# Reordering of the bias-row step and the first residual-bias add in the prologue of a fused cross-attention and MoE schedule

A Trainium2 kernel in raw Bass, reviewed for correctness before it was run.

## The reference

~~~python
import numpy as np
import jax
import jax.numpy as jnp
def _softmax(x, axis=-1):
    return jax.nn.softmax(x, axis=axis)
def _gelu(x):
    return jax.nn.gelu(x, approximate=True)
def _silu(x):
    return jax.nn.silu(x)
def _sigmoid(x):
    return jax.nn.sigmoid(x)
def _layernorm(x, axis=-1, eps=1e-05):
    m = jnp.mean(x, axis=axis, keepdims=True)
    v = jnp.var(x, axis=axis, keepdims=True)
    return (x - m) / jnp.sqrt(v + eps)
def _scatter_add(tgt, idx, src, axis=0):
    return tgt.at[idx].add(src)
def _segment_sum(src, seg, n):
    return jax.ops.segment_sum(src, seg, n)
kernel_name = 'mk_xattn_ffn_d1_seqx_r4_11aa29'
def setup_inputs(seed: int=0):
    np.random.seed(seed)
    _w = jnp.asarray
    def _rec_inputs():
        import jax
        import jax.numpy as jnp
        _rk = jax.random.key(seed)
        x = 2.818e-05 + 1 * jax.random.normal(jax.random.fold_in(_rk, 1), (8, 512, 256), jnp.float32)
        _lenS = 512 - jax.random.randint(jax.random.fold_in(_rk, 7), (8,), 0, max(1, 512 // 4) + 1, jnp.int32)
        _lenS2 = 512 - jax.random.randint(jax.random.fold_in(_rk, 8), (8,), 0, max(1, 512 // 4) + 1, jnp.int32)
        _ctx_2048P = jax.random.normal(jax.random.fold_in(_rk, 11), (8, 16, 512), jnp.float32)
        _ctx_2048c = jax.random.dirichlet(jax.random.fold_in(_rk, 511), 0.3 * jnp.ones((16,), jnp.float32), (8, 512))
        _ctx_2048t = jnp.einsum('bsk,bkd->bsd', _ctx_2048c, _ctx_2048P)
        _ctx_2048t = _ctx_2048t * jax.lax.rsqrt(jnp.mean(jnp.square(_ctx_2048t)) + 1e-12) * 0.953939
        ctx_2048 = -0.000125008 + 0.999885 * (_ctx_2048t + 0.3 * jax.random.normal(jax.random.fold_in(_rk, 611), (8, 512, 512), jnp.float32))
        _validS = jnp.arange(512)[None, :] < _lenS[:, None]
        _validS2 = jnp.arange(512)[None, :] < _lenS2[:, None]
        _causal = jnp.tril(jnp.ones((512, 512), dtype=bool))
        mask_BxS2_fk1 = jnp.where(jnp.broadcast_to(_validS2[:, :], (8, 512)), 1.0, 0.0).astype(jnp.float32)
        return (x, ctx_2048, mask_BxS2_fk1)
    x, ctx_2048, mask_BxS2_fk1 = _rec_inputs()
    def _L0_xattn_setup():
        import jax, jax.numpy as jnp
        import numpy as np
        B, S, T = (32, 128, 128)
        SRC_SIZE, TGT_SIZE, OUT_SIZE, NUM_HEAD = (512, 256, 256, 8)
        HEAD_DIM = OUT_SIZE // NUM_HEAD
        key = jax.random.key(seed)
        ks = jax.random.split(key, 12)
        src = jax.random.normal(ks[0], (B, S, SRC_SIZE), dtype=jnp.float32)
        tgt = jax.random.normal(ks[1], (B, T, TGT_SIZE), dtype=jnp.float32)
        src_mask = (jax.random.uniform(ks[2], (B, S)) > 0.3).astype(jnp.float32)
        src_mask = src_mask.at[:, 0].set(1.0)
        tgt_mask = (jax.random.uniform(ks[3], (B, T)) > 0.3).astype(jnp.float32)
        tgt_mask = tgt_mask.at[:, 0].set(1.0)
        def lin(k, out_f, in_f):
            return jax.random.normal(k, (out_f, in_f), dtype=jnp.float32) / np.sqrt(in_f)
        W_src = lin(ks[4], 2 * OUT_SIZE, SRC_SIZE)
        b_src = jnp.zeros((2 * OUT_SIZE,), jnp.float32)
        W_tgt = lin(ks[5], OUT_SIZE, TGT_SIZE)
        b_tgt = jnp.zeros((OUT_SIZE,), jnp.float32)
        W_out = lin(ks[6], OUT_SIZE, OUT_SIZE + TGT_SIZE)
        b_out = jnp.zeros((OUT_SIZE,), jnp.float32)
        return {'src': src, 'tgt': tgt, 'src_mask': src_mask, 'tgt_mask': tgt_mask, 'W_src': W_src, 'b_src': b_src, 'W_tgt': W_tgt, 'b_tgt': b_tgt, 'W_out': W_out, 'b_out': b_out}
    _L0_xattn_all = _L0_xattn_setup()
    _L0_xattn_in = {k: v for k, v in _L0_xattn_all.items() if k in ('W_src', 'b_src', 'W_tgt', 'b_tgt', 'W_out', 'b_out')}
    del _L0_xattn_all
    def _L0_ffn_setup():
        import jax, jax.numpy as jnp
        import numpy as np
        B, L, D = (4, 256, 256)
        E, H, K = (16, 128, 8)
        EPS = 1e-12
        def _l2norm(v, axis=-1):
            n = jnp.sqrt(jnp.sum(v * v, axis=axis, keepdims=True))
            return v / jnp.maximum(n, EPS)
        if __name__ == '__main__':
            out = reference(**setup_inputs())
            print(out.shape)
        key = jax.random.key(seed)
        ks = jax.random.split(key, 8)
        s = lambda fan_in: 1.0 / np.sqrt(fan_in)
        return {'x': jax.random.normal(ks[0], (B, L, D), jnp.float32), 'gate_w': jax.random.normal(ks[1], (E, D), jnp.float32) * s(D), 'w_gate': jax.random.normal(ks[2], (E, D, H), jnp.float32) * s(D), 'w_up': jax.random.normal(ks[3], (E, D, H), jnp.float32) * s(D), 'w_down': jax.random.normal(ks[4], (E, H, D), jnp.float32) * s(H), 'sw_gate': jax.random.normal(ks[5], (D, H), jnp.float32) * s(D), 'sw_up': jax.random.normal(ks[6], (D, H), jnp.float32) * s(D), 'sw_down': jax.random.normal(ks[7], (H, D), jnp.float32) * s(H)}
    _L0_ffn_all = _L0_ffn_setup()
    _L0_ffn_in = {k: v for k, v in _L0_ffn_all.items() if k in ('gate_w', 'w_gate', 'w_up', 'w_down', 'sw_gate', 'sw_up', 'sw_down')}
    del _L0_ffn_all
    return {'x': x, 'ctx_2048': ctx_2048, 'mask_BxS2_fk1': mask_BxS2_fk1, 'L0_xattn_W_src': _L0_xattn_in['W_src'], 'L0_xattn_b_src': _L0_xattn_in['b_src'], 'L0_xattn_W_tgt': _L0_xattn_in['W_tgt'], 'L0_xattn_b_tgt': _L0_xattn_in['b_tgt'], 'L0_xattn_W_out': _L0_xattn_in['W_out'], 'L0_xattn_b_out': _L0_xattn_in['b_out'], 'L0_ffn_gate_w': _L0_ffn_in['gate_w'], 'L0_ffn_w_gate': _L0_ffn_in['w_gate'], 'L0_ffn_w_up': _L0_ffn_in['w_up'], 'L0_ffn_w_down': _L0_ffn_in['w_down'], 'L0_ffn_sw_gate': _L0_ffn_in['sw_gate'], 'L0_ffn_sw_up': _L0_ffn_in['sw_up'], 'L0_ffn_sw_down': _L0_ffn_in['sw_down']}
def reference(x, ctx_2048, mask_BxS2_fk1, L0_xattn_W_src, L0_xattn_b_src, L0_xattn_W_tgt, L0_xattn_b_tgt, L0_xattn_W_out, L0_xattn_b_out, L0_ffn_gate_w, L0_ffn_w_gate, L0_ffn_w_up, L0_ffn_w_down, L0_ffn_sw_gate, L0_ffn_sw_up, L0_ffn_sw_down):
    import jax
    import jax.numpy as jnp
    def _L0_xattn_ref(src, tgt, src_mask, tgt_mask, W_src, b_src, W_tgt, b_tgt, W_out, b_out):
        import jax, jax.numpy as jnp
        import numpy as np
        B, S, T = (32, 128, 128)
        SRC_SIZE, TGT_SIZE, OUT_SIZE, NUM_HEAD = (512, 256, 256, 8)
        HEAD_DIM = OUT_SIZE // NUM_HEAD
        b, s, _ = src.shape
        t = tgt.shape[1]
        src_trans = jnp.einsum('bsf,of->bso', src, W_src) + b_src
        tgt_trans = jnp.einsum('btf,of->bto', tgt, W_tgt) + b_tgt
        src_trans = src_trans * src_mask[:, :, None]
        tgt_trans = tgt_trans * tgt_mask[:, :, None]
        src_key, src_val = jnp.split(src_trans, 2, axis=2)
        k = src_key.reshape(b, s, NUM_HEAD, HEAD_DIM)
        v = src_val.reshape(b, s, NUM_HEAD, HEAD_DIM)
        q = tgt_trans.reshape(b, t, NUM_HEAD, HEAD_DIM)
        scores = jnp.einsum('bthd,bshd->bhts', q, k) / np.sqrt(HEAD_DIM)
        scores = jnp.where(src_mask[:, None, None, :] == 0, -jnp.inf, scores)
        attn = jax.nn.softmax(scores, axis=-1)
        tgt_update = jnp.einsum('bhts,bshd->bthd', attn, v).reshape(b, t, OUT_SIZE)
        cat_tgt = jnp.concatenate([tgt, tgt_update], axis=2)
        return jnp.einsum('btf,of->bto', cat_tgt, W_out) + b_out
    def _L0_ffn_ref(x, gate_w, w_gate, w_up, w_down, sw_gate, sw_up, sw_down):
        import jax, jax.numpy as jnp
        import numpy as np
        B, L, D = (4, 256, 256)
        E, H, K = (16, 128, 8)
        EPS = 1e-12
        def _l2norm(v, axis=-1):
            n = jnp.sqrt(jnp.sum(v * v, axis=axis, keepdims=True))
            return v / jnp.maximum(n, EPS)
        if __name__ == '__main__':
            out = reference(**setup_inputs())
            print(out.shape)
        b, l, d = x.shape
        xf = x.reshape(-1, d)
        logits = _l2norm(xf) @ _l2norm(gate_w).T
        scores = jax.nn.sigmoid(logits)
        topk_scores, topk_idx = jax.lax.top_k(scores, K)
        topk_w = topk_scores / jnp.sum(topk_scores, axis=-1, keepdims=True)
        combine = jnp.sum(jax.nn.one_hot(topk_idx, E, dtype=xf.dtype) * topk_w[..., None], axis=1)
        g = jnp.einsum('nd,edh->neh', xf, w_gate)
        u = jnp.einsum('nd,edh->neh', xf, w_up)
        y = jnp.einsum('neh,ehd->ned', jax.nn.silu(g) * u, w_down)
        routed = jnp.einsum('ned,ne->nd', y, combine)
        shared = jax.nn.silu(xf @ sw_gate) * (xf @ sw_up) @ sw_down
        return (routed + shared).reshape(b, l, d)
    x = x + _L0_xattn_ref(ctx_2048, _layernorm(x, axis=-1), mask_BxS2_fk1, mask_BxS2_fk1, L0_xattn_W_src, L0_xattn_b_src, L0_xattn_W_tgt, L0_xattn_b_tgt, L0_xattn_W_out, L0_xattn_b_out)
    x = x + _L0_ffn_ref(_layernorm(x, axis=-1), L0_ffn_gate_w, L0_ffn_w_gate, L0_ffn_w_up, L0_ffn_w_down, L0_ffn_sw_gate, L0_ffn_sw_up, L0_ffn_sw_down)
    return x
_drawn_inputs = setup_inputs
def setup_inputs(seed=0):
    import zlib
    import numpy as np
    out = dict(_drawn_inputs(seed))
    spreads = {'L0_xattn_b_src': (0.0, 0.1), 'L0_xattn_b_tgt': (0.0, 0.457), 'L0_xattn_b_out': (0.0, 0.1)}
    factors = {}
    for name, (base, spread) in spreads.items():
        noise = np.random.default_rng([zlib.crc32(name.encode()), seed]).standard_normal(out[name].shape)
        drawn = base * np.exp(spread * noise) if base else spread * noise
        out[name] = jnp.asarray(drawn.astype(out[name].dtype))
    for name, factor in factors.items():
        out[name] = (out[name] * factor).astype(out[name].dtype)
    return out
~~~

## The kernel before

This version failed with a data race:

~~~text
RaceCondition: Single-core race (core 0)
READ(x1) without proper synchronization with prior op WRITE(x1) which is Pool instruction #16, but this READ is only synchronized with Pool instructions through #15.
Prior Instruction I-12214 :  PL TensorTensor out=[dt.float32@x1_set:[[8192, 128], [1, 1024]]] in=[dt.float32@x1_set:[[8192, 128], [1, 1024]], dt.float32@bo_rows_set:[[256, 128], [0, 4], [1, 256]]] op=AluOpType.add  update:S[x_bo]++1
Current Instruction I-9228 : DVE TensorTensor wait:S[x_bo]>=1 out=[dt.float32@x1_set:[[8192, 128], [1, 512]]] in=[dt.float32@ps2_set:[[512, 128], [1, 512]], dt.float32@x1_set:[[8192, 128], [1, 512]]] op=AluOpType.add  update:S[y_add]++1
~~~

Parts that the change does not touch are left out, as marked.

~~~python
from collections import Counter
from contextlib import ExitStack
import concourse.bass as bass
from concourse import mybir
F32 = mybir.dt.float32
F32R = mybir.dt.float32r
I32 = mybir.dt.int32
ALU = mybir.AluOpType
ACT = mybir.ActivationFunctionType
AX = mybir.AxisListType
B, S, D, F = 8, 512, 256, 512
HEADS, HD = 8, 32
E, H = 16, 128
NG = 2 * B
NU = 8 * NG
LN_EPS = 1e-5
L2_EPS = 1e-12
MASKED = -1e30
RSQRT_SEED = 0x5F3759DF
NB = 6
SLOTS = (0, 1, 2, 3, 4, 5, 0, 1, 4, 5, 2, 3, 0, 1, 4, 5)
NR = 3
NC = 4
NEARLY = 5
LAG = 2
NH = LAG + 1
N_LN1, N_LN2, N_GROWS, N_GATE = 24, 28, 18, 14
TODO = [(b, e) for b in range(B) for e in range(E + 1)]
def order():
    def chain(name, count, *key):
        return [(name, *key, i) for i in range(count)]
    out = []
    def run(c, k=None):
        k = len(c) if k is None else min(k, len(c))
        out.extend(c[:k])
        del c[:k]
    def pieces(g):
        if g >= NG:
            return []
        b, j = divmod(g, 2)
        own = [(0, [("q", g)]), (0.5, [("cut_q", g)]), (1.25, [("k", g)]),
               (1.5, [("cut_k", g), ("bias_row", g), ("stack", g, 0), ("stack", g, 1)] if g < 2 else
                [("cut_k", g), ("stack", g, 0), ("stack", g, 1)]),
               (3.5, [("stack", g, 2)]),
               (5.5, [("stack", g, 3)] if g < 2 else [("bias_row", g), ("stack", g, 3)]),
               (3, [("y", b, 0, j)]), (2, [("v", b, j)])]
        if j == 0:
            return [(0, [("mask_bias", b)]), *own]
        own.append((7.75, [("load_x", b + 2), ("load_mask", b + 2)] if b + 2 < B else []))
        if b + 1 < B:
            own += [((4.75, 5, 5.5, 6, 6.5, 7.5)[k], ahead(b + 1, k)) for k in range(6)]
        return own
    def ahead(b, part):
        if part >= 4:
            return [("turn_x", b, part - 4)]
        return [("ctx", b, part)] + ([("load_ctx", b + 1)] if part == 3 and b + 1 < B else [])
    def both_max(g, h, qs):
        return [("max", g, h, q) for q in qs]
    def ln1_of(b):
        return chain("ln1", N_LN1, b) + [("x_bo", b)]
    out.append(("first_loads",))
    out.append(("ones",))
    ln = chain("ln1", N_LN1, 0)
    run(ln, 8)
    out.append(("wt_hi",))
    out.extend(("ctx", 0, k) for k in range(4))
    out.append(("ws_hi",))
    run(ln)
    out += [("load_x", 2), ("load_ctx", 1), ("wt_lo",), ("mask_bias", 0), ("turn_x", 0, 0), ("turn_x", 0, 1),
            ("ws_lo",), ("wo",)]
    ln = ln1_of(1)
    run(ln, 6)
    out += [("q", 0), ("cut_q", 0)]
    run(ln, 10)
    out += [("k", 0), ("cut_k", 0), ("bias_row", 0), *[("stack", 0, h) for h in range(4)]]
    for half in range(2):
        out.append(("v", 0, half))
        run(ln, 6)
    out += [("bo",), ("x_bo", 0), *both_max(0, 0, range(4)), ("y", 0, 0, 0), *both_max(0, 1, range(4)), ("y", 0, 0, 1), ("shift", 0, 0)]
    run(ln)
    out += [*both_max(0, 2, range(4)), ("q", 1)]
    for n in range(2):
        out.append(("scores", n))
    out += [("k", 1), ("cut_q", 1), ("cut_k", 1), ("load_mask", 2), ("bias_row", 1), ("stack", 1, 0), ("stack", 1, 1),
            *both_max(0, 3, range(4)), ("shift", 0, 1), ("stack", 1, 2), ("stack", 1, 3)]
    for k in range(6):
        out += ahead(1, k)
    grows = chain("grows", N_GROWS)
    norm, gating = chain("ln2", N_LN2, 0), chain("gating", N_GATE, 0)
    for g in range(NG):
        b, j = divmod(g, 2)
        slots = {n / 4: [] for n in range(32)}
        if g + 1 < NG:
            when = [(t, n // 2, n % 2) for n, t in enumerate((0, 0.5, 1, 1.5, 2.5, 3.5, 4.5, 5.5))]
            if g == 0:
                when = [(min(t + 1, 7), h, p) for t, h, p in when]
            for at, h, p in when:
                slots[at] += both_max(g + 1, h, (2 * p, 2 * p + 1))
            slots[2.5 if g else 3.5].append(("shift", g + 1, 0))
            slots[7.5].append(("shift", g + 1, 1))
        if g + 2 < NG:
            for at, p in pieces(g + 2):
                slots[min(at + 2, 7.25) if g == 0 and at < 7.25 else at] += p
        if g > 0:
            slots[0.5].append(("turn_s", g - 1))
            slots[1.75] += [("turn_r", g - 1), ("cut_u", g - 1)]
        slots[0.25].append(("e_add", g, 0, 0))
        slots[1.25].append(("e_add", g, 0, 1))
        slots[3.75].append(("e_add", g, 1, 0))
        slots[5.25].append(("e_add", g, 1, 1))
        slots[4.75].append(("attend", g, 0))
        slots[7.25].append(("attend", g, 1))
        if j == 0 and b > 0:
            slots[5].append(("y", b - 1, 1, 0))
            slots[6].append(("y", b - 1, 1, 1))
        if g == NG - 2:
            slots[2.25].append(("second_starts",))
            slots[4].append(("early_w", 0))
            slots[6].append(("early_w", 1))
            for n in range(3, 8):
                slots[n + 0.75] += norm[:7]
                del norm[:7]
        if g == NG - 1:
            slots[0].append(("early_w", 2))
            slots[1].append(("turn_x2", 0, 0))
            slots[2].append(("turn_x2", 0, 1))
            slots[3].append(("early_w", 3))
            slots[4].append(("early_w", 4))
            slots[5.75] += gating[:1]
            slots[6] += gating[1:6]
            slots[6.75] += gating[6:11]
            slots[7.5] += gating[11:]
        c = grows if g == 1 else ln1_of(b + 2) if j == 0 and b + 2 < B else []
        for s in range(8):
            n = 8 * g + s
            out.extend(slots[s])
            if n + 2 < NU:
                out.append(("scores", n + 2))
            out.extend(slots[s + 0.25] + slots[s + 0.5] + slots[s + 0.75])
            run(c, 4)
        run(c)
    out += [("turn_s", NG - 1), ("turn_c", 0), ("turn_r", NG - 1), ("cut_u", NG - 1), ("y", B - 1, 1, 0),
            ("y", B - 1, 1, 1), ("first_ends",)]
    cb, split = 0, NEARLY
    turned = {0}
    tail = []
    def load_c(upto):
        nonlocal cb
        while cb < min(upto, B * E) and cb // E in turned:
            out.append(("load_c", cb))
            cb += 1
    load_c(NC)
    c = []
    for n in range(len(TODO) + LAG):
        b, e = TODO[min(n, len(TODO) - 1)]
        if n < len(TODO):
            if b == 0:
                while split < min(e + 3, E + 1):
                    out.append(("split_w", split))
                    split += 1
            load_c(b * E + min(e, E) + NC)
            out.append(("gate_up", n))
            if b + 1 < B:
                if e == 0:
                    c = chain("ln2", N_LN2, b + 1)
                if e < 10:
                    run(c, 3)
                if e == 10:
                    run(c)
                    out.append(("turn_x2", b + 1, 0))
                if e == 11:
                    out.append(("turn_x2", b + 1, 1))
                if e == 12:
                    c = chain("gating", N_GATE, b + 1)
                if 12 <= e < 15:
                    run(c, 6)
                if e == 15:
                    run(c)
                    out.append(("turn_c", b + 1))
                    turned.add(b + 1)
            if tail and e in (3, 4):
                out.append(("store", tail[0], e - 3))
                if e == 4:
                    tail.pop(0)
        if n >= LAG:
            out.append(("down", n - LAG))
            if TODO[n - LAG][1] == E:
                tail.append(TODO[n - LAG][0])
    out += [("store", B - 1, 0), ("store", B - 1, 1)]
    return out
ORDER = order()
COUNT = {}
_seen = Counter()
for _step in ORDER:
    _seen[_step[0]] += 1
    COUNT[_step] = _seen[_step[0]]
RING3 = [s for s in ORDER[:ORDER.index(("first_ends",))]
         if s[0] in ("q", "k", "v", "y", "max", "shift", "turn_x", "turn_s", "turn_r", "turn_x2", "turn_c", "bo")
         or s[0] == "attend" and s[2] == 1 or s in (("gating", 0, 0), ("grows", 0), ("grows", N_GROWS - 1))]
RING2 = [s for s in ORDER[ORDER.index(("first_ends",)):]
         if s[0] in ("turn_x2", "turn_c", "store") or (s[0] == "gating" and s[2] == 0)]
BANK = {s: i % 3 for i, s in enumerate(RING3)} | {s: i % 2 for i, s in enumerate(RING2)}
BANK_BEFORE = dict(zip(RING3[3:], RING3)) | dict(zip(RING2[2:], RING2))
class Waiter:
    def __init__(self, engine):
        self.engine, self.passed = engine, {}
    def wait_ge(self, sem, value):
        if self.passed.get(sem.name, 0) < value:
            self.passed[sem.name] = value
            self.engine.wait_ge(sem, value)
def hi3(ah, al, bh, bl):
    return [(ah, bh), (ah, bl), (al, bh)]
def f32(ap):
    return ap.bitcast(F32)
def build(nc, x, ctxT, mask, WsT, bs_k, bs_v, WtT, bt, WoT, bo, gate, wg, wu, wd, ident, out):
    cscr = nc.dram_tensor("combine_scratch", (B, E, S), F32, kind="Internal").ap()
    with ExitStack() as top:
        made = {}
        def sem(name):
            if name not in made:
                made[name] = top.enter_context(nc.semaphore(name))
            return made[name]
        P = [top.enter_context(nc.psum_tensor(f"ps{i}", [128, 512], F32)) for i in range(4)]
        STP = [top.enter_context(nc.psum_tensor(f"pst{i}", [128, 2, 512], F32)) for i in range(2)]
        GP = [P[0][:, :], P[1][:, :], STP[1][:, 0, :], STP[1][:, 1, :]]
        YP = STP[0]
        at_first_end = ORDER.index(("first_ends",))
        early_steps = set(ORDER[:at_first_end])
        def bank(step):
            return P[BANK[step] + (0 if step in early_steps else 2)][:, :]
        def maker(stack):
            return lambda name, shape, dt=F32: stack.enter_context(nc.sbuf_tensor(name, shape, dt))
        sb = maker(top)
        ID = sb("ident_sb", [128, 128])
        X1 = sb("x1", [128, 4 * B, D])
        GTh, GTl = sb("gth", [128, 2, E], F32R), sb("gtl", [128, 2, E], F32R)
        small = {(tag, n): sb(f"rs_{n}_{tag}", shape) for n in "ab"
                 for tag, shape in (("1", [128, 4]), ("2", [128, 8]), ("g", [E, 1]))}
        p1 = ExitStack()
        s1 = maker(p1)
        early_at = -(-nc.sbuf_base // 32) * 32
        CR = s1("ctx_raw", [128, 4, S])
        CH, CL = s1("ctx_h", [128, 4, S], F32R), s1("ctx_l", [128, 4, S], F32R)
        WSh, WSl = s1("wsrc_h", [128, 4, 512], F32R), s1("wsrc_l", [128, 4, 512], F32R)
        WTh, WTl = s1("wtgt_h", [128, 2, D], F32R), s1("wtgt_l", [128, 2, D], F32R)
        FB = s1("f_buf", [128, 2, S])
        PH = {n: s1(f"{n}_h", [128, S], F32R) for n in "qk"}
        PL = {n: s1(f"{n}_l", [128, S], F32R) for n in "qk"}
        XTh, XTl = s1("xt_h", [128, 2, S], F32R), s1("xt_l", [128, 2, S], F32R)
        XN = s1("xn", [128, 4, D])
        MB = s1("mask_rows", [128, 2, S])
        BVB, BO = s1("bv_cols", [128, 2, 128]), s1("bo_rows", [128, D])
        late_at = nc.sbuf_base
        WOh, WOl = s1("wout_h", [128, 4, D], F32R), s1("wout_l", [128, 4, D], F32R)
        QS, KS = s1("q_stack", [128, 2, 4, S], F32R), s1("k_stack", [128, 2, 4, S], F32R)
        VB = s1("v_buf", [128, 2, 4, HEADS, HD])
        EB = s1("e_buf", [128, NB, 2, S])
        ES = s1("e_sums", [128, 2, 2, S])
        UB, OS, SS = s1("u_buf", [128, S]), s1("o_sb", [128, S]), s1("sum_sb", [128, S])
        ON = s1("ones_sb", [128, 128])
        BK, BT, BV = s1("bk", [128, 2]), s1("bt", [128, 2]), s1("bv", [128, 2])
        shift_rows = s1("shift_rows", [97, 2, S], F32R)
        MR, NM = shift_rows[96:97, :, :], shift_rows[0:2, 0, :]
        MX = s1("mx", [128, 2, 4, 4])
        ST1, MV1, RS1 = s1("st1", [128, 4, 6]), s1("mv1", [128, 4, 2]), s1("rs1", [128, 4])
        VE1 = s1("ve1", [128, 4])
        RU = s1("ru", [128, 4, 4, 1])
        GW = s1("gate_sb", [E, D])
        GN, GR = s1("gate_n", [E, 1]), s1("gate_r", [E, 1])
        UTh, UTl = s1("ut_h", [128, 2, S], F32R), s1("ut_l", [128, 2, S], F32R)
        wt_raw = EB[:, 0, :, :].rearrange("p a b -> p (a b)")[:, 0:512].rearrange("p (k o) -> p k o", k=2)
        wo_raw = EB[:, 1, :, :].rearrange("p a b -> p (a b)").rearrange("p (k o) -> p k o", k=4)
        ws_raw = [EB[:, n, :, :].rearrange("p a b -> p (a b)").rearrange("p (k o) -> p k o", k=2) for n in (2, 3)]
        place = [early_at]
        def s2(name, shape, dt=F32):
            t = nc.alloc_sbuf_tensor_at(name, shape, dt, offset=place[0])
            size = 4
            for n in shape[1:]:
                size *= n
            place[0] += -(-size // 32) * 32
            return t
        WR = s2("w_raw", [128, NR, 6, 128])
        X2h, X2l = s2("x2_h", [128, 2, 2, S], F32R), s2("x2_l", [128, 2, 2, S], F32R)
        XM = s2("xm", [128, 4, D])
        ST2, MV2, RS2 = s2("st2", [128, 4, 6]), s2("mv2", [128, 4, 2]), s2("rs2", [128, 8])
        VE2, V2, RN = s2("ve2", [128, 8]), s2("v2", [128, 4]), s2("rn", [128, 4])
        LG, SC, REP = s2("lg", [128, 4, E]), s2("sc", [128, 4, E]), s2("rep", [128, 4, E])
        T8, TS8 = s2("t8", [128, 4, 8]), s2("ts8", [128, 4, 1])
        CT = s2("ct", [E, S])
        CB = s2("cb", [128, NC, S])
        assert place[0] + NEARLY * 24 * D <= late_at, "the first experts' weights come before the first phase ends"
        WX = s2("weights2", [128, E + 1, 6 * D], F32R)
        SG, QB = s2("sg", [128, 2, S]), s2("qb", [128, 2, S])
        HHB, HLB = s2("hh", [128, NH, S], F32R), s2("hl", [128, NH, S], F32R)
        YT = s2("yt", [128, 2, S])
        OB = s2("ob", [128, 2, D])
# ... lines 297 to 300 left out
        def bank_free(step):
# ... lines 302 to 307 left out
            if kind == "k":
                return sem("k_lo"), COUNT[s]
            if kind == "bo":
                return sem("bo"), 1
            if kind == "v":
                return sem("v_f"), COUNT[s]
            if kind == "y":
                return sem("y_add"), COUNT[s]
            if kind == "max":
                return sem("max"), COUNT[s]
            if kind == "shift":
                return sem("nm"), COUNT[s]
            if kind == "turn_x":
# ... lines 321 to 336 left out
        def stacked(g, h):
            return sem(f"stack{g % 2}{h}"), 96 * (g // 2 + 1)
        def scores_done(g, h):
            return sem("s_t"), COUNT["scores", 8 * g + 4 * (h // 2) + 3]
# ... lines 341 to 346 left out
        def row_loaded(g):
            return sem(f"bias_row{g % 2}"), 16 * (g // 2 + 1)
        def nm_loaded(g, a):
            return sem(f"ld_nm{g % 2}{a}"), 32 * (g // 2 + 1)
# ... lines 351 to 356 left out
        SMALL = 16 * 5
        LN1, LN2 = N_LN1, N_LN2
        split_order = [s for s in ORDER if s[0] in ("early_w", "split_w")]
        W_AT = {s[1]: i + 1 for i, s in enumerate(split_order)}
# ... lines 361 to 370 left out
        def sync_program(engine):
# ... lines 372 to 378 left out
            for step in ORDER:
                kind = step[0]
                if kind == "first_loads":
# ... lines 382 to 387 left out
                    load_mask(engine, 0)
                    for dst, src in ((BT, bt), (BK, bs_k), (BV, bs_v), (BO, rows(bo, D)),
                                     (GW, gate)):
                        engine.dma_start(dst[:, :], src).then_inc(sem("ld_small"), 16)
# ... lines 392 to 403 left out
                elif kind == "load_ctx":
                    b = step[1]
                    sp.wait_ge(sem("ctx_lo"), 4 * b)
                    load_ctx(engine, b)
                elif kind == "bias_row":
                    g = step[1]
                    sp.wait_ge(sem("ones"), 3)
# ... lines 411 to 413 left out
                    row = MR[:, (g // 2) % 2, :].rearrange("a (h s) -> a h s", h=1).to_broadcast([1, 4, S])
                    engine.dma_start(f32(KS[96:97, g % 2, :, :]), f32(row)).then_inc(sem(f"bias_row{g % 2}"), 16)
                elif kind == "stack":
                    _, g, h = step
                    z, r = g % 2, slice(32 * h, 32 * h + 32)
                    n = sem(f"stack{z}{h}")
                    sp.wait_ge(sem("q_lo"), g + 1)
                    sp.wait_ge(sem("k_lo"), g + 1)
# ... lines 422 to 425 left out
                    for at, src in ((0, PH["k"]), (32, PH["k"]), (64, PL["k"])):
                        engine.dma_start(f32(KS[at:at + 32, z, h, :]), f32(src[r, :])).then_inc(n, 16)
                elif kind == "shift":
                    _, g, a = step
                    sp.wait_ge(sem("nm"), COUNT[step])
# ... lines 431 to 433 left out
                elif kind == "second_starts":
# ... lines 435 to 439 left out
                    sp.wait_ge(sem("y_add"), COUNT["y", B - 1, 0, 1])
                    sp.wait_ge(sem("x_bo"), B)
                    sp.wait_ge(sem("mask_bias"), B)
                    for z in range(2):
                        for h in range(4):
                            sp.wait_ge(sem(f"stack{z}{h}"), 96 * B)
                    for e in range(NR):
                        load_w(e)
# ... lines 448 to 472 left out
        def tensor_program(engine):
# ... lines 474 to 490 left out
            for step in ORDER:
# ... lines 492 to 541 left out
                elif kind == "max":
# ... lines 543 to 547 left out
                    engine.matmul(ps, QS[0:97, z, h, 128 * q:128 * q + 128], KS[0:97, z, h, :], start=True,
                                  stop=True).then_inc(sem("s_max"), 1)
                elif kind == "shift":
                    _, g, a = step
                    pe.wait_ge(sem("max"), COUNT["max", g, 2 * a + 1, 3])
# ... lines 553 to 597 left out
                elif kind == "turn_r":
# ... lines 599 to 601 left out
                    turns([(ps[:, 128 * q:128 * q + 128], SS[:, 128 * q:128 * q + 128]) for q in range(4)], sem("r_turned"))
                elif kind == "bo":
                    pe.wait_ge(sem("ld_wo"), 16)
                    pe.wait_ge(sem("bv_cols"), 2)
# ... lines 606 to 669 left out
        def scalar_program(engine):
# ... lines 671 to 673 left out
            for step in ORDER:
# ... lines 675 to 702 left out
                elif kind == "cut_q":
# ... lines 704 to 708 left out
                    copy(PH["q"][:, :], FB[:, g % 2, :]).then_inc(sem("q_hi"), 1)
                elif kind == "cut_k":
                    g = step[1]
                    act.wait_ge(sem("k"), g + 1)
# ... lines 713 to 717 left out
                elif kind == "v":
# ... lines 719 to 722 left out
                    copy(VB[:, b % 2, 2 * half:2 * half + 2, :, :].rearrange("p n h d -> p (n h d)"), bank(step)).then_inc(
                        sem("v_f"), 1)
                elif kind == "shift":
                    act.wait_ge(sem("mx_t"), COUNT[step])
                    if COUNT[step] > 1:
                        prev = [s for s in ORDER if s[0] == "shift"][COUNT[step] - 2]
                        act.wait_ge(*nm_loaded(prev[1], prev[2]))
                    copy(NM[:, :], bank(step)[0:2, :], scale=-1.0).then_inc(sem("nm"), 1)
# ... lines 731 to 771 left out
                elif kind == "second_starts":
# ... lines 773 to 777 left out
                    act.wait_ge(sem("y_add"), COUNT["y", B - 1, 0, 1])
                    act.wait_ge(sem("x_bo"), B)
                    for z in range(2):
                        for h in range(4):
                            act.wait_ge(sem(f"stack{z}{h}"), 96 * B)
                elif kind in ("early_w", "split_w"):
                    e = step[1]
# ... lines 785 to 843 left out
        def vector_program(engine):
            dve = Waiter(engine)
            for step in ORDER:
# ... lines 847 to 891 left out
                elif kind == "q":
# ... lines 893 to 899 left out
                    engine.scalar_tensor_tensor(out=FB[:, g % 2, :], in0=bank(step), scalar=BT[:, j:j + 1],
                                                in1=MB[:, b % 2, :], op0=ALU.add, op1=ALU.mult).then_inc(sem("q_f"), 1)
                elif kind == "cut_k":
                    g = step[1]
                    dve.wait_ge(sem("k_hi"), g + 1)
                    engine.scalar_tensor_tensor(out=PL["k"][:, :], in0=bank(("k", g)), scalar=BK[:, g % 2:g % 2 + 1],
                                                in1=f32(PH["k"][:, :]), op0=ALU.add, op1=ALU.subtract).then_inc(
                                                    sem("k_lo"), 1)
                elif kind == "bo":
                    for k in range(2):
                        dve.wait_ge(sem("ld_small"), SMALL)
# ... lines 911 to 913 left out
                    dve.wait_ge(sem("bo_t"), 1)
                    engine.tensor_tensor(BO[:, :], bank(step)[:, 0:D], BO[:, :], ALU.add).then_inc(sem("bo"), 1)
                elif kind == "y":
                    _, b, part, half = step
                    xs = X1[:, 4 * b + 2 * half:4 * b + 2 * half + 2, :]
                    dve.wait_ge(sem("y"), COUNT[step])
                    if part == 0:
                        dve.wait_ge(sem("x_bo"), b + 1)
                    else:
                        dve.wait_ge(sem("y_add"), COUNT["y", b, 0, half])
                    engine.tensor_tensor(xs, bank(step).rearrange("p (n d) -> p n d", n=2), xs, ALU.add).then_inc(
                        sem("y_add"), 1)
                elif kind == "max":
                    _, g, h, q = step
                    dve.wait_ge(sem("s_max"), COUNT[step])
                    if g >= 2:
                        dve.wait_ge(sem("mx_t"), COUNT["shift", g - 2, h // 2])
                    engine.tensor_reduce(MX[:, g % 2, q, h:h + 1], bank(step), AX.X, ALU.max).then_inc(sem("max"), 1)
                elif kind == "turn_s":
# ... lines 933 to 962 left out
                elif kind == "second_starts":
                    dve.wait_ge(sem("k"), NG)
                    dve.wait_ge(sem("q_lo"), NG)
                    dve.wait_ge(sem("x_bo"), B)
                    dve.wait_ge(sem("ctx_lo"), 4 * B)
                    for z in range(2):
                        for h in range(4):
                            dve.wait_ge(sem(f"stack{z}{h}"), 96 * B)
                elif kind == "early_w":
                    e, i = step[1], W_AT[step[1]] - 1
# ... lines 973 to 1076 left out
        def gpsimd_program(engine):
            pool = Waiter(engine)
            for step in ORDER:
# ... lines 1080 to 1086 left out
                elif kind == "ctx":
                    _, b, k = step
                    pool.wait_ge(sem("ctx_hi"), 4 * b + k + 1)
                    engine.tensor_tensor(CL[:, k, :], CR[:, k, :], f32(CH[:, k, :]), ALU.subtract).then_inc(
                        sem("ctx_lo"), 1)
                elif kind == "x_bo":
                    b = step[1]
                    xs = X1[:, 4 * b:4 * b + 4, :]
                    bo4 = BO[:, :].rearrange("p (a d) -> p a d", a=1).to_broadcast([128, 4, D])
                    pool.wait_ge(sem("ln1"), LN1 * (b + 1))
                    pool.wait_ge(sem("bo"), 1)
                    engine.tensor_tensor(xs, xs, bo4, ALU.add).then_inc(sem("x_bo"), 1)
                elif kind == "wo":
                    pool.wait_ge(sem("wo_hi"), 1)
# ... lines 1101 to 1145 left out
def kernel(x, ctx_2048, mask_BxS2_fk1, L0_xattn_W_src, L0_xattn_b_src, L0_xattn_W_tgt, L0_xattn_b_tgt,
# ... lines 1147 to 1153 left out
    ins = {
# ... lines 1155 to 1162 left out
        "WoT": c(a(L0_xattn_W_out).T),
        "bo": c(a(L0_xattn_b_out)),
        "gate": c(a(L0_ffn_gate_w)),
        "wg": c(np.concatenate([a(L0_ffn_w_gate), a(L0_ffn_sw_gate)[None]])),
# ... lines 1167 to 1171 left out
    aps = {n: nc.dram_tensor(f"in_{n}", v.shape, mybir.dt.from_np(v.dtype), kind="ExternalInput").ap()
           for n, v in ins.items()}
    out = nc.dram_tensor("out_x", (B * S, D), F32, kind="ExternalOutput").ap()
# ... lines 1175 to 1178 left out
~~~

## The change

The change places the step that folds the value bias into the output-bias row (`("bo",)`) and batch 0's residual add (`("x_bo", 0)`) directly after the first key stacks, ahead of the two value projections. Batch 1's layer-norm chain, which ends in `("x_bo", 1)`, then finishes behind them. The Pool therefore performs the residual adds in batch order, which is the order that the `x_bo` counter in the `y` steps assumes. Banks and counts are derived from `ORDER`, so they follow the new sequence.

~~~diff
--- before.py
+++ after.py
@@ -71,13 +71,14 @@
     ln = ln1_of(1)
     run(ln, 6)
     out += [("q", 0), ("cut_q", 0)]
     run(ln, 10)
-    out += [("k", 0), ("cut_k", 0), ("bias_row", 0), *[("stack", 0, h) for h in range(4)]]
+    out += [("k", 0), ("cut_k", 0), ("bias_row", 0), *[("stack", 0, h) for h in range(4)], ("bo",),
+            ("x_bo", 0)]
     for half in range(2):
         out.append(("v", 0, half))
         run(ln, 6)
-    out += [("bo",), ("x_bo", 0), *both_max(0, 0, range(4)), ("y", 0, 0, 0), *both_max(0, 1, range(4)), ("y", 0, 0, 1), ("shift", 0, 0)]
+    out += [*both_max(0, 0, range(4)), ("y", 0, 0, 0), *both_max(0, 1, range(4)), ("y", 0, 0, 1), ("shift", 0, 0)]
     run(ln)
     out += [*both_max(0, 2, range(4)), ("q", 1)]
     for n in range(2):
         out.append(("scores", n))
~~~

## The check

The check is the build for the chip, then a run in the instruction-level simulator with its race detector on. The run must end, and the outputs must be finite and agree with the reference within bounds. The ways it can end:

A. it passes
B. a data race: two accesses to the same memory (SBUF, PSUM or DRAM) that nothing orders, a PSUM bank conflict among them
C. a semaphore race: a wait that different increments can meet, or an increment or clear that is not ordered with a wait and can change what the wait sees
D. deadlock or hang: instructions wait on each other for ever, whether the build finds the cycle, the simulator stops, or the run times out
E. NaN or inf turns up in an output or on the way
F. wrong values: finite, but they differ from the reference by more than the check allows
G. a read of memory that was never written or still holds another tile's data, or an access out of bounds
H. the build refuses the kernel: no space, an operand or instruction that the hardware rules do not allow, or a check of the builder such as low-precision accumulation
I. the chip stops the program with an error

## The review, before the run

**Order of the `x_bo` increments.** `ln1_of(1)` has 24 `ln1` entries plus `("x_bo", 1)`, 25 in all. The prologue takes 6, then 10, then up to 6 after each value half, so 22 are out after `("v", 0, 0)`. The last three, with `x_bo 1`, come out after `("v", 0, 1)`.

In the old list `("x_bo", 0)` stood behind that point. The Pool's first increment was batch 1's, while DVE's `y` for batch 0 waits for `x_bo` at `b + 1` = 1. That matches the report: synchronized through Pool #15, write at #16.

In the new list `x_bo 0` precedes the loop, so increment 1 is batch 0 and increment 2 is batch 1. Later ones come from `ln1_of(b + 2)` at even `g`, giving 2, 3, …, 7 in order. Only the Pool increments the semaphore, so `dve.wait_ge(sem("x_bo"), b + 1)` names the right write for every batch.

**Inputs of `x_bo 0`.** It waits for `ln1` at 24 and `bo` at 1. All of batch 0's `ln1` steps are emitted before batch 1's chain begins, so 24 means batch 0 has finished reading its rows of X1. `bo` at 1 orders the read of BO after DVE's write. Batch 1 waits for 48.

**PSUM ring.** This deserves the least trust, because `bo` is in `RING3` and its neighbours change banks.
- The ring now starts `turn_x 0,0`; `turn_x 0,1`; `q 0`; `k 0`; `bo`; `v 0,0`; `v 0,1`; `max`…, on banks 0, 1, 2, 0, 1, 2, 0, 1….
- `bo` follows `turn_x 0,1` in bank 1, `v 0,0` follows `q 0` in bank 2, and `v 0,1` follows `k 0` in bank 0, with `k_lo` at 1.
- `max 0,0,0` follows `bo`, and `bank_free` gives `sem("bo"), 1`, raised by the DVE add that reads the bank. The next two `max` steps follow the two `v` steps, with `v_f` at 1 and 2.
- From there on the ring is unchanged, since the same three entries are only permuted.

`BANK`, `BANK_BEFORE` and `COUNT` are all recomputed from `ORDER`.

**Deadlock.** DVE's `bo` step supplies `bv_cols`, then waits for `bo_t`. PE's `bo` waits for `ld_wo`, `bv_cols` and its bank.
- Before `bo`, DVE needs batch 1's `ln1` steps 0–15, `q 0` and `cut_k 0`. Those depend on PE's q and k, which precede PE's `bo`.
- The Pool stalls at `x_bo 0` until DVE finishes, but batch 0's `ctx_lo` and `wo` are both earlier in its list.
- Sync does not wait for `bo`. No cycle appears.

**Waits that might have been implied by the old place.** On DVE only batch 1's remaining `ln1` steps moved behind `bo`. On PE only the two `v` steps did; they use the same context and `W_src` tensors as `k 0`. The explicit waits for `ld_small` (80 = 5 × 16), `ones`, `ld_wo`, `bv_cols` and `bo_t` cover the operands of `bo`.

**Buffer reuse.** `wo_raw` lies in `EB[:, 1]`. Exponentials reach it only after score matmuls that PE issues after `bo`, so moving `bo` earlier only widens that gap. XN's rewrite by batch 1 and the XT buffers keep their places relative to `turn_x`, `q` and `y`. The second-phase overlay still waits for `x_bo` at `B`.

**Numerics.** The arithmetic is unchanged. Softmax weights sum to one, so adding `bv` times the second half of W_out to the bias row is exact algebra. X1 receives the bias once per batch, after layer norm has read it.

**Remaining doubt.** The old run stopped early, so later code was not exercised by it, and several bank-release lines are not shown. Nothing in the moved region points to a second unordered access.

Chances: A 0.81, B 0.07, C 0.02, D 0.03, E 0.01, F 0.03, G 0.01, H 0.01, I 0.01.

Forecast: A.

## The result

The version deadlocked.

~~~text
DeadlockException: Deadlock detected!
simulate(): machine quiescent with 51 timeline(s) still parked — deadlock:
  core 0 I-12236: parked on SemWait { wait: SyncWait { sync_type: semaphore, id: 164, ant_name: Some("exp"), wait_mode: sem_ge_imm, wait_value: Some(7), wait_reg: None }, receive_overhead_ns: 8 }
  core 0 I-1328: parked on DeviceAcquire { device: Engine { engine: PE, component: WAIT_STAGE }, role: OTHER, parts: DeviceParts { mask: 65535, mode: 0 } }
  core 0 I-1328: parked on SemWait { wait: SyncWait { sync_type: semaphore, id: 117, ant_name: Some("k_lo"), wait_mode: sem_ge_imm, wait_value: Some(3), wait_reg: None }, receive_overhead_ns: 29 }
  core 0 I-1329: parked on DeviceAcquire { device: Engine { engine: PE, component: WAIT_STAGE }, role: OTHER, parts: DeviceParts { mask: 65535, mode: 0 } }
  core 0 I-1330: parked on DeviceAcquire { device: Engine { engine: PE, component: WAIT_STAGE }, role: OTHER, parts: DeviceParts { mask: 65535, mode: 0 } }
  core 0 I-1331: parked on DeviceAcquire { device: Engine { engine: PE, component: WAIT_STAGE }, role: OTHER, parts: DeviceParts { mask: 65535, mode: 0 } }
  core 0 I-1333: parked on DeviceAcquire { device: Engine { engine: PE, component: WAIT_STAGE }, role: OTHER, parts: DeviceParts { mask: 65535, mode: 0 } }
  core 0 I-1334: parked on DeviceAcquire { device: Engine { engine: PE, component: WAIT_STAGE }, role: OTHER, parts: DeviceParts { mask: 65535, mode: 0 } }
  core 0 I-1335: parked on DeviceAcquire { device: Engine { engine: PE, component: WAIT_STAGE }, role: OTHER, parts: DeviceParts { mask: 65535, mode: 0 } }
  core 0 I-1336: parked on DeviceAcquire { device: Engine { engine: PE, component: WAIT_STAGE }, role: OTHER, parts: DeviceParts { mask: 65535, mode: 0 } }
  core 0 I-1344: parked on DeviceAcquire { device: Engine { engine: PE, component: WAIT_STAGE }, role: OTHER, parts: DeviceParts { mask: 65535, mode: 0 } 
~~~

## The repair

A later version passed the same check. Against the failing version:

~~~diff
--- before.py
+++ after.py
@@ -32,21 +32,21 @@
     out = []
     def run(c, k=None):
         k = len(c) if k is None else min(k, len(c))
         out.extend(c[:k])
         del c[:k]
     def pieces(g):
         if g >= NG:
             return []
         b, j = divmod(g, 2)
-        own = [(0, [("q", g)]), (0.5, [("cut_q", g)]), (1.25, [("k", g)]),
-               (1.5, [("cut_k", g), ("bias_row", g), ("stack", g, 0), ("stack", g, 1)] if g < 2 else
-                [("cut_k", g), ("stack", g, 0), ("stack", g, 1)]),
+        own = [(0, [("q", g)]), (0.5, [("cut_q", g)]), (1.25, [("k", g), ("cut_k", g)]),
+               (1.5, [("bias_row", g), ("stack", g, 0), ("stack", g, 1)] if g < 2 else
+                [("stack", g, 0), ("stack", g, 1)]),
                (3.5, [("stack", g, 2)]),
                (5.5, [("stack", g, 3)] if g < 2 else [("bias_row", g), ("stack", g, 3)]),
                (3, [("y", b, 0, j)]), (2, [("v", b, j)])]
         if j == 0:
             return [(0, [("mask_bias", b)]), *own]
         own.append((7.75, [("load_x", b + 2), ("load_mask", b + 2)] if b + 2 < B else []))
         if b + 1 < B:
             own += [((4.75, 5, 5.5, 6, 6.5, 7.5)[k], ahead(b + 1, k)) for k in range(6)]
         return own
@@ -76,19 +76,19 @@
             ("x_bo", 0)]
     for half in range(2):
         out.append(("v", 0, half))
         run(ln, 6)
     out += [*both_max(0, 0, range(4)), ("y", 0, 0, 0), *both_max(0, 1, range(4)), ("y", 0, 0, 1), ("shift", 0, 0)]
     run(ln)
     out += [*both_max(0, 2, range(4)), ("q", 1)]
     for n in range(2):
         out.append(("scores", n))
-    out += [("k", 1), ("cut_q", 1), ("cut_k", 1), ("load_mask", 2), ("bias_row", 1), ("stack", 1, 0), ("stack", 1, 1),
+    out += [("k", 1), ("cut_k", 1), ("cut_q", 1), ("load_mask", 2), ("bias_row", 1), ("stack", 1, 0), ("stack", 1, 1),
             *both_max(0, 3, range(4)), ("shift", 0, 1), ("stack", 1, 2), ("stack", 1, 3)]
     for k in range(6):
         out += ahead(1, k)
     grows = chain("grows", N_GROWS)
     norm, gating = chain("ln2", N_LN2, 0), chain("gating", N_GATE, 0)
     for g in range(NG):
         b, j = divmod(g, 2)
         slots = {n / 4: [] for n in range(32)}
         if g + 1 < NG:
~~~

## Which parts matter

Each of these was run through the same check:

- only the part of the repair at lines 41 to 43 (from `own = [(0, [("q", g)]), (0.5, [("cut_q", g)]), (1.25, [("k", g)]),`) of the failing version: passed the check
- only the part of the repair at lines 85 to 85 (from `out += [("k", 1), ("cut_q", 1), ("cut_k", 1), ("load_mask", 2), ("bias`) of the failing version: deadlocked, as before

## Why

The cycle lies in lines that the change does not touch: the schedule of the `g == 0` trip in `order()`.

For `g == 0`, `pieces(2)` is shifted by `min(at + 2, 7.25)`. This puts `("k", 2)` from 1.25 to 3.25 and `("cut_k", 2)` from 1.5 to 3.5.

Slot 3.5 already holds two maxima: 2.5 becomes 3.5 through `min(t + 1, 7)`, with `h` 2 and `p` 0. `slots[2.5 if g else 3.5].append(("shift", g + 1, 0))` then adds the shift, and `pieces` is appended last. The emitted order is:

`k 2`; `max 1,2,0`; `max 1,2,1`; `shift 1,0`; `cut_k 2`; `stack 2,0`; `stack 2,1`.

The first four are consecutive entries of `RING3`, while `cut_k` and `stack` are not in the ring. The bank index is `i % 3`, so `shift 1,0` takes the bank of `k 2`. `BANK_BEFORE` pairs the two, and `bank_free` gives `return sem("k_lo"), COUNT[s]`. Since `k 2` is the third `k`, the value is 3. That is the tool's PE wait, `k_lo` at 3.

In code order the waiters and holders are:
- PE: `shift 1,0`, behind `k 2`, waits for `k_lo` 3.
- DVE: `cut_k 2` raises `k_lo` to 3, but first runs `dve.wait_ge(sem("k_hi"), g + 1)`, which is 3.
- ACT: `shift 1,0` stands before `cut_k 2` and runs `act.wait_ge(sem("mx_t"), COUNT[step])`, also 3, because shifts 0,0 and 0,1 come first. `mx_t` comes from PE's `shift 1,0`.

So PE waits for DVE, DVE for ACT's later `cut_k 2`, and ACT for PE. ACT's increment of `k_hi` and PE's increment of `mx_t` are in lines left out. They are inferred from the waits and from `q_hi` in `cut_q`.

The wait for `exp` at 7 fits as a consequence. Scores 0 to 5 precede ACT's blocked shift in `ORDER`, and `scores 6` is emitted only at `s == 4`. The engine of I-12236 and where `exp` is raised are not shown.

The change under review is not the origin. It permutes `bo`, `v 0,0` and `v 0,1` inside the ring, and the distance of three between `k 2` and `shift 1,0` is the same before and after. The earlier version stopped at its race. Whether it would have reached this deadlock is not run.

The `x_bo` move did its work: the failing version reported no race, and the later version, which keeps the move, passed.

**Repair.** The lines that matter are 41 to 43, where `("cut_k", g)` joins `("k", g)` at 1.25. For `g == 0` both now land at 3.25, ahead of slot 3.5. ACT and DVE reach `cut_k 2` before `shift 1,0`, so `k_lo` 3 can arrive without the shift. This removes the cycle and does not hide it. That part alone passed.

Line 85 swaps `cut_q 1` and `cut_k 1`. Alone it still deadlocked, and it does not touch `k 2` or the shift, so it has nothing to do with the fault.

For `g` of 1 and above, `cut_k` at 1.5 already preceded the shift at 2.5 and `turn_r` at 1.75, the third ring entry after `k`. No such cycle is found there by counting. A repair confined to `g == 0` is not run.

## On a chip

It would hang on a chip too: the three engines wait on semaphores that none of them can raise, and the skill page "Debugging Trainium Hangs" names an unsatisfiable set of semaphore waits as a cause of hangs. ACT and DVE run in strict order, and the TensorE page lets PE pull only weight loads ahead, so no reordering breaks the cycle; no run on a chip is shown.

## The review in hindsight

The review correctly traced the `x_bo` increments and the early ring. It stopped following the ring at "From there on the ring is unchanged, since the same three entries are only permuted." That is true, but it took an unchanged ring for a sound one. The earlier version had never been run past its race.

The deadlock section then covered only `bo` and its neighbours and ended with "No cycle appears." The closing doubt said "later code was not exercised by it", yet the review gave D only 0.03 and never traced the bank ring through the main loop.

Printed lines were enough to raise the alarm. Expanding the slots for `g == 0` gives `k 2`, two `max`, `shift 1,0`, then `cut_k 2`. With three banks the shift needs the bank of `k 2`, which `bank_free` ties to `k_lo`. DVE's `cut_k` waits for `k_hi`, and ACT's list puts its shift, with its `mx_t` wait, ahead of its `cut_k`. The tie inside slot 3.5, where the shift is appended before `pieces`, was the thing to look for.

## What to carry to other kernels

When a version stopped early on one fault, code behind that point has not been tested, so review it as new even if the next change leaves it alone. For a ring of PSUM banks driven by one global order, check for every entry that the steps which drain the entry one ring length earlier stand before it in the order of every engine involved. Look first at trips with shifted slot times, where steps that were apart fall into one slot and the order of appending decides.
